# A change to a kernel

A Trainium2 kernel in raw Bass. Each change is traced through the code before it is run; then its result is given, and at the end why.

## The inputs

The reference program's inputs, by name, type and shape:

~~~text
L0_attn_x: float32 [8, 1024, 256]
L0_attn_W_dt: float32 [256, 256]
L0_attn_b_dt: float32 [256]
L0_attn_W_B: float32 [8, 256]
L0_attn_W_C: float32 [8, 256]
L0_attn_A_log: float32 [256, 8]
L0_attn_D_param: float32 [256]
L0_ffn_gate_w: float32 [15, 256]
L0_ffn_fc1_w: float32 [15, 512, 256]
L0_ffn_fc1_b: float32 [15, 512]
L0_ffn_geglu_mult: float32 [15, 256]
L0_ffn_fc2_w: float32 [15, 256, 256]
L0_ffn_fc2_b: float32 [15, 256]
L0_ffn_s_fc1_w: float32 [1024, 256]
L0_ffn_s_fc1_b: float32 [1024]
L0_ffn_s_geglu_mult: float32 [512]
L0_ffn_s_fc2_w: float32 [256, 512]
L0_ffn_s_fc2_b: float32 [256]
~~~

## The kernel

This version passes the check below. Parts that the changes do not touch are left out, as marked.

~~~python
from contextlib import ExitStack
import concourse.bass as bass
from concourse import mybir
F32 = mybir.dt.float32
I32 = mybir.dt.int32
U32 = mybir.dt.uint32
BF16 = mybir.dt.bfloat16
ALU = mybir.AluOpType
ACT = mybir.ActivationFunctionType
AX = mybir.AxisListType
ds = bass.ds
P = 128
# ... lines 13 to 19 left out
SEG = 10
# ... lines 21 to 25 left out
def model_kernel(nc, x, W_dt_t, b_dt, W_bc_t, A_log, D_param, gate_t, fc1_t, fc1_b, mult_t, fc2_t,
                 fc2_b, s_fc1_t, s_fc1_b, s_mult, s_fc2_t, s_fc2_b, out):
    NB, T, D = x.shape
# ... lines 29 to 31 left out
    TOK = NB * T
# ... lines 33 to 40 left out
    GT = 4
    GROUPS = TILES // GT
    def group_rows(t, g):
        return t[ds(g * (GT * P), GT * P), :].rearrange("(p i) d -> p i d", i=GT)
# ... lines 45 to 47 left out
    x_mid = nc.dram_tensor("x_mid", (TOK, D), F32, kind="Internal").ap()
# ... lines 49 to 52 left out
    with ExitStack() as ctx:
        def sb(name, shape, dt=F32):
            return ctx.enter_context(nc.sbuf_tensor(name, shape, dt))
# ... lines 56 to 63 left out
        def wait(eng, signal, count):
            if not isinstance(count, int) or count > 0:
                eng.wait_ge(signal, count)
# ... lines 67 to 87 left out
        def sems(name, n=2):
            return [sem(f"{name}{i}") for i in range(n)]
        bank = ctx.enter_context(nc.psum_tensor("bank", [P, 8, 512], F32))
        arena_x = sb("arena_x", [P, KD * TOK])
        arena_dt = sb("arena_dt", [P, KD * TOK])
        xT = arena_x[:, :].rearrange("p (k t) -> p k t", k=KD)
        dtT = arena_dt[:, :].rearrange("p (k t) -> p k t", k=KD)
        w1 = arena_dt[:, 0:KD * E * 2 * F].rearrange("p (k e f) -> p k (e f)", k=KD, e=E)
        w2 = arena_x[:, 0:KD * E * D].rearrange("p (k e f) -> p k (e f)", k=KD, e=E)
        b1 = arena_x[:, KD * E * D:KD * E * D + E * 2 * F]
# ... lines 98 to 105 left out
        G1 = 10
        group_of = [j * GROUPS // G1 for j in range(G1)]
        group_of += [g for g in range(GROUPS) if g not in group_of]
        def shared_expert(phase_sb, weights, g0, n, to, summed_up=None):
            sh = Memory()
            def sb(name, shape):
                return phase_sb(f"{name}_from{g0}", shape)
            sw1, sb1, sw2, sb2 = weights
            xm = [sb(f"xm{s}", [P, GT, D]) for s in range(2)]
# ... lines 115 to 118 left out
            (xa_turned, xaT_made, gate_done, x_done, gelu_made, glu_made, o_done, bias_in, acc_made) = [sem(name) for name in (
                "xa_turned", "xaT_made", "gate_done", "x_done", "gelu_made", "glu_made", "o_done", "bias_in",
                "acc_made")]
            xa_loaded, xm_loaded, stored = sems("xa_loaded"), sems("xm_loaded"), sems("sh_stored")
            sh.stored = stored
            def load_xa(sp, j, s):
                wait(sp, xa_turned, j - 1)
                sp.dma_start(xa[s][:], group_rows(x_norm, group_of[j + g0])).then_inc(xa_loaded[s], 16)
            def load_xm(sp, j, s):
                if not isinstance(j, int) or j > 1:
                    sp.wait_ge(stored[s], (j - s) * 8)
                sp.dma_start(xm[s][:], group_rows(x_mid, group_of[j + g0])).then_inc(xm_loaded[s], 16)
            def store(sp, j, s):
                if summed_up is None:
                    sp.wait_ge(acc_made, 2 * (j + 1))
                else:
                    summed_up(sp, j)
                sp.dma_start(group_rows(to, group_of[j + g0]), xm[s][:]).then_inc(stored[s], 16)
            def move(sp, j, s):
# ... lines 138 to 141 left out
                load_xm(sp, j, s)
            def move_last(sp):
                for j in (n - 2, n - 1):
                    store(sp, j, j % 2)
                for s in range(2):
                    sp.wait_ge(stored[s], 16 * len(range(s, n, 2)))
            def products(pe, weights_ready):
# ... lines 149 to 170 left out
                def fc2(j, s):
                    pe.wait_ge(glu_made, KS * (j + 1))
                    for p in range(2):
                        wait(pe, acc_made, 2 * (j - 1) + p + 1)
# ... lines 175 to 202 left out
            def glu_part(dve, j, s, i):
# ... lines 204 to 208 left out
                dve.scalar_tensor_tensor(sglu[s][:, i, :], bank[:, 2 * (i % 2) + 1, :], sb1[:, i:i + 1],
                                         sgel[i % 2][:], ALU.add, ALU.mult).then_inc(glu_made, 1)
# ... lines 211 to 213 left out
            def add_out(dve, j, s):
                dve.wait_ge(xm_loaded[s], (j - s) * 8 + 16)
                dve.tensor_tensor(xm[s][:], xm[s][:], sb2[:].unsqueeze(1).to_broadcast([P, GT, D]), ALU.add)\
                   .then_inc(bias_in, 1)
                dve.wait_ge(bias_in, j + 1)
                for p in range(2):
                    dve.wait_ge(o_done, 2 * j + p + 1)
                    dve.tensor_tensor(xm[s][:, 2 * p:2 * p + 2, :], xm[s][:, 2 * p:2 * p + 2, :],
                                      bank[:, 6 + p, :].rearrange("p (i d) -> p i d", i=2), ALU.add)\
                       .then_inc(acc_made, 1)
            sh.load_xm, sh.store, sh.xm, sh.acc_made = load_xm, store, xm, acc_made
# ... lines 225 to 227 left out
        with ExitStack() as part:
            def sb(name, shape, dt=F32):
                return part.enter_context(nc.sbuf_tensor(name, shape, dt))
# ... lines 231 to 237 left out
            def sb(name, shape, dt=F32):
                return weights_part.enter_context(nc.sbuf_tensor(name, shape, dt))
# ... lines 240 to 245 left out
            def sb(name, shape, dt=F32):
                return load_part.enter_context(nc.sbuf_tensor(name, shape, dt))
# ... lines 248 to 251 left out
            stats = [sb(f"stats{s}", [P, GT, 6]) for s in range(2)]
# ... lines 253 to 258 left out
            bc_kept, bc_sent = sem("bc_kept"), sems("bc_sent", 4)
# ... lines 260 to 263 left out
            x_loaded, skip_stored = sems("x_loaded", 4), sems("skip_stored", 4)
# ... lines 265 to 270 left out
            with nc.Block() as block:
                @block.sync
                def _(sp):
                    sp.dma_start(wdt[:], W_dt_t.rearrange("(k p) e -> p k e", p=P)).then_inc(c_loaded, 16)
                    sp.dma_start(wbc[:], W_bc_t.rearrange("(k p) n -> p k n", p=P)).then_inc(c_loaded, 16)
                    sp.dma_start(dbc[:], D_param.partition_broadcast(P)).then_inc(c_loaded, 16)
# ... lines 277 to 279 left out
                    def load(g, c):
                        sp.dma_start(xin[c][:], group_rows(x_rows, g)).then_inc(x_loaded[c], 16)
# ... lines 282 to 286 left out
                    def step(it, c, g):
# ... lines 288 to 290 left out
                        sp.dma_start(group_rows(x_skip, g), xin[c][:]).then_inc(skip_stored[c], 16)
# ... lines 292 to 301 left out
                def _(pool):
# ... lines 303 to 314 left out
                    def rstds(g, s):
# ... lines 316 to 318 left out
                        pool.tensor_scalar(rstd[s][:], meanvar[s][:, :, 1], EPS, None, ALU.add).then_inc(eps_added, 1)
# ... lines 320 to 322 left out
                        pool.tensor_tensor(rstd[s][:], rstd[s][:], minus_half[:].to_broadcast([P, GT]), ALU.pow)\
# ... lines 324 to 327 left out
                    def add_skip(g, c):
                        pool.wait_ge(dx_made, g + 1)
                        pool.tensor_tensor(xin[c][:], xin[c][:], dx[c % 2][:], ALU.add).then_inc(skip_made, 1)
                    def add_log(j, s):
# ... lines 332 to 335 left out
                        pool.tensor_tensor(dt_j, dt_j, mag[s][:], ALU.add).then_inc(sp_made, 1)
# ... lines 337 to 351 left out
                def _(dve):
                    def measure(g, c):
# ... lines 354 to 357 left out
                        for i in range(GT):
                            dve.bn_stats(stats[s][:, i, :], xin[c][:, i, :]).then_inc(stats_made, 1)
# ... lines 360 to 362 left out
                        for i in range(GT):
                            last = dve.bn_aggr(meanvar[s][:, i, :], stats[s][:, i, :])
                        last.then_inc(aggregated, 1)
                    def times_d(g, s):
                        dve.wait_ge(xn_made, g + 1)
                        wait(dve, skip_made, g - 1)
                        dve.tensor_tensor(dx[s][:], xn[s][:], dbc[:].unsqueeze(1).to_broadcast([P, GT, D]), ALU.mult)\
                           .then_inc(dx_made, 1)
                    def positive(j, s):
                        dve.wait_ge(projected, j + 1)
                        settle(dve)
                        for e in range(KD):
                            last = dve.tensor_scalar(dtT[:, e, ds(j * CH, CH)], bank[:, 2 * s + e, :], bdt[:, e:e + 1],
                                                     0.0, ALU.add, ALU.max)
# ... lines 377 to 447 left out
                def _(act):
# ... lines 449 to 456 left out
                    def normalise(g, c):
# ... lines 458 to 462 left out
                        for i in range(GT):
                            last = act.activation(xn[s][:, i, :], xin[c][:, i, :], ACT.Identity, bias=off[s][:, i:i + 1],
# ... lines 465 to 498 left out
            gT = arena_x[:, :].rearrange("p (k b t) -> p k b t", k=KD, b=NB)
            dtT4 = arena_dt[:, :].rearrange("p (k b t) -> p k b t", k=KD, b=NB)
            fast_part = ExitStack()
            def sb(name, shape, dt=F32):
                return fast_part.enter_context(nc.sbuf_tensor(name, shape, dt))
# ... lines 504 to 523 left out
            b_loaded = sems("b_loaded", BUFS)
# ... lines 525 to 529 left out
            acc_loaded, acc_stored = sems("acc_loaded"), sems("acc_stored")
            dt_tanh, dt_made, g_made = sem("dt_tanh"), sem("dt_made"), sem("g_made")
            UNITS = NB * N
            with nc.Block() as block:
                @block.scalar
                def _(act):
# ... lines 536 to 539 left out
                    def make_dt(b):
                        act.wait_ge(dt_tanh, b + 1)
                        act.activation(dtT4[:, :, b, :], dtT4[:, :, b, :], ACT.Identity, bias=dt_mid[:, 0:1],
# ... lines 543 to 555 left out
                    def scale_y(j, q):
                        b, n = j // N, j % N
                        order = ON_ACT.index(q)
                        act.wait_ge(turned, BY_PE * j + q + 1)
                        wait(act, y_summed, BY_ACT * (j - 2) + order + 1)
                        for i, t in enumerate(STEPS[q]):
                            at = (t - 4) * D
                            last = act.activation(scaled[j % 2][:, at:at + D],
# ... lines 564 to 600 left out
                def _(pool):
# ... lines 602 to 604 left out
                    def add_square(j):
                        b, n = j // N, j % N
                        pool.wait_ge(sq_taken, j + 1)
                        if n > 0:
                            wait(pool, sq_made, b * (N - 1) + n - 1)
                            pool.tensor_tensor(sq[b % 2][:], sq[b % 2][:], sq_one[j % 2][:], ALU.add).then_inc(sq_made, 1)
                    times_dt(0, 1)
                    for j in range(UNITS):
                        b, n = j // N, j % N
                        for hf in range(2):
# ... lines 615 to 620 left out
                            pool.tensor_tensor(
                                state[j % STATES][:, :, here], gT[:, :, b, here],
                                b_all[j % BUFS][:, here].unsqueeze(1).to_broadcast([P, KD, TH]), ALU.mult).then_inc(u_made, 1)
# ... lines 624 to 630 left out
                def _(pe):
                    def turn(j, q):
# ... lines 633 to 635 left out
                        elif q == 1:
                            wait(pe, y_added, BY_DVE * j)
                        elif q == 4:
# ... lines 639 to 677 left out
                def _(dve):
# ... lines 679 to 687 left out
                    def scan(j, k):
# ... lines 689 to 691 left out
                        dve.tensor_tensor_scan(h, decay(k), h, 0.0, ALU.mult, ALU.add).then_inc(scanned, 1)
                    def add_y(j, q):
                        b, n = j // N, j % N
                        order = ON_DVE.index(q)
# ... lines 696 to 699 left out
                        for i, t in enumerate(STEPS[q]):
                            last = dve.scalar_tensor_tensor(
                                y_acc[b % 2][:, t, :], bank[:, TURN + (BY_PE * j + q) % 2, i * D:(i + 1) * D],
                                c_tok[:, b * TB + t, n:n + 1], y_acc[b % 2][:, t, :], ALU.mult, ALU.add)
                        last.then_inc(y_added, 1)
                    def take_sum(b):
                        dve.wait_ge(y_summed, BY_ACT * N * (b + 1))
                        flat = y_acc[b % 2][:].rearrange("p t d -> p (t d)")
                        for at, n, which in ((4 * D, 2 * D, SUM), (6 * D, D, SUM_SQ)):
                            dve.tensor_tensor(flat[:, at:at + n], flat[:, at:at + n], bank[:, which, 0:n], ALU.add)\
# ... lines 710 to 731 left out
                def _(sp):
# ... lines 733 to 739 left out
                    def store(b):
                        sp.wait_ge(y_added, (b + 1) * (N * BY_DVE))
                        sp.wait_ge(sum_taken, (b + 1) * BY_ACT)
                        sp.dma_start(rows_of(x_mid, b), halves(y_acc[b % 2])).then_inc(acc_stored[b % 2], 16)
                    def load_b(j):
                        b, n = j // N, j % N
                        wait(sp, u_made, 2 * (j - BUFS + 1))
                        sp.dma_start(b_all[j % BUFS][:], bc_rows[n, b * T:(b + 1) * T].partition_broadcast(P))\
# ... lines 748 to 765 left out
            with nc.If(rescaled > 0):
                nc.all_engine_barrier()
                scan_part = ExitStack()
                def sb(name, shape, dt=F32):
                    return scan_part.enter_context(nc.sbuf_tensor(name, shape, dt))
# ... lines 771 to 782 left out
                z_made, tanh_z, dA_made, scanned = sems("z_made"), sems("tanh_z"), sems("dA_made"), sems("scanned")
# ... lines 784 to 800 left out
                with nc.Block() as block:
# ... lines 802 to 812 left out
                    def _(pool):
                        def body(it, s, seg, L):
                            wait(pool, scanned[s], it)
                            z = rows(dA[s], L)
                            for k in range(KD):
                                last = pool.tensor_tensor(
                                    z[:, k], dtT4[:, k, :, ds(seg * SEG, L)].unsqueeze(1).to_broadcast([P, N, NB, L]),
                                    a_neg[:, k, :].unsqueeze(2).unsqueeze(3).to_broadcast([P, N, NB, L]), ALU.mult)
# ... lines 821 to 860 left out
                    def _(dve):
                        dve.tensor_copy(pick[:], ident[0:2 * N, 0:2 * N].unsqueeze(2).to_broadcast([2 * N, 2 * N, P]))\
# ... lines 863 to 865 left out
                        def body(it, s, seg, L):
                            at = ds(seg * SEG, L)
                            uu, cc = rows(u, L), rows(hc, L)
                            dve.wait_ge(b_spread, seg + 1)
                            for k in range(KD):
                                for half_no in range(2):
                                    n0 = half_no * HN
                                    last = dve.tensor_tensor(
                                        uu[:, k, n0:n0 + HN], gT[:, k, :, at].unsqueeze(1).to_broadcast([P, HN, NB, L]),
# ... lines 875 to 886 left out
                            dve.tensor_tensor(grid(h0), grid(t1), u3[:, :, :, 0], ALU.add).then_inc(h0_made, 1)
# ... lines 888 to 891 left out
                            dve.tensor_reduce(norm2[:], bank[:, 4, 0:W].rearrange("p (r b) -> p b r", r=R), AX.X,
                                              ALU.add).then_inc(norm2_made, 1)
                            dve.wait_ge(norm_made, seg + 1)
                            dve.tensor_scalar(norm[:], norm[:], 1e-8, None, ALU.add).then_inc(eps_in, 1)
# ... lines 896 to 900 left out
                            dve.tensor_tensor(u3[:, :, :, 0], grid(h0), scale[:].unsqueeze(1).to_broadcast([P, R, NB]),
# ... lines 902 to 904 left out
                            dve.tensor_tensor_scan(h[:, 0:W * L], dA[s][:, 0:W * L], u[:, 0:W * L], 0.0, ALU.mult,
                                                   ALU.add).then_inc(scanned[s], 1)
# ... lines 907 to 917 left out
                            for k in range(KD):
                                last = dve.tensor_reduce(gT[:, k, :, at], cc[:, k].rearrange("p n b t -> p b t n"), AX.X,
                                                         ALU.add)
# ... lines 921 to 926 left out
                def sb(name, shape, dt=F32):
                    return turn_part.enter_context(nc.sbuf_tensor(name, shape, dt))
                ycp = sb("ycp", [P, KD, P])
                xs = sb("xs", [P, D])
                x2 = sb("x2", [P, D])
                y_copied, y_turned, xs_loaded, x2_made, x2_stored = (
                    sem("y_copied"), sem("y_turned"), sem("xs_loaded"), sem("x2_made"), sem("x2_stored"))
                with nc.Block() as block:
                    @block.sync
                    def _(sp):
                        def body(i):
# ... lines 938 to 940 left out
                            sp.dma_start(x_mid[ds(i * P, P), :], x2[:]).then_inc(x2_stored, 16)
# ... lines 942 to 959 left out
                    def _(dve):
                        def body(i):
                            dve.wait_ge(xs_loaded, 16 * (i + 1))
                            dve.wait_ge(y_turned, i + 1)
                            wait(dve, x2_stored, 16 * i)
                            dve.tensor_tensor(x2[:], xs[:], bank[:, 0, 0:D], ALU.add).then_inc(x2_made, 1)
                        rounds(dve, TILES, body)
                turn_part.close()
                end_phase()
        with ExitStack() as part:
            def sb(name, shape, dt=F32):
                return part.enter_context(nc.sbuf_tensor(name, shape, dt))
            weight = sb("weight", [P, TILES, TOPK])
            row_i = sb("row_i", [P, TILES, TOPK], I32)
            tile_expert = sb("tile_expert", [1, XT], I32)
            tile_row = sb("tile_row", [P, 2], I32)
            owner = sb("owner", [P, 2])
            b2 = sb("b2", [P, E * D])
            shared_weights = (sb("sw1", [P, KD, 2 * FS]), sb("sb1", [P, 2 * KS]), sb("sw2", [P, KS, D]),
                              sb("sb2", [P, D]))
            sw1, sb1, sw2, sb2 = shared_weights
            route_part = ExitStack()
# ... lines 982 to 988 stand in the diff
            over = arena_x[:, left:left + E * TILES].rearrange("p (e i) -> p e i", e=E)
            all_logits = arena_dt[:, left:left + TILES * (E + 1)].rearrange("p (i e) -> p i e", e=E + 1)
            gate = sb("gate", [P, KD, E])
            xnT = [sb(f"xnT{c}", [P, KD, GN]) for c in range(4)]
            stats = [sb(f"statsb{c}", [P, GT, 6]) for c in range(2)]
            meanvar = [sb(f"meanvarb{c}", [P, GT, 2]) for c in range(4)]
            rstd = [sb(f"rstdb{c}", [P, GT]) for c in range(4)]
            minus_mean = [sb(f"minus_meanb{c}", [P, GT]) for c in range(2)]
            off = [sb(f"offb{c}", [P, GT]) for c in range(4)]
            best = [sb(f"best{c}", [P, GT, 8]) for c in range(2)]
            best_at = [sb(f"best_at{c}", [P, GT, 8], U32) for c in range(2)]
            all_best = sb("all_best", [P, TILES, TOPK])
            best_f = [sb(f"best_f{c}", [P, GT, TOPK]) for c in range(2)]
            spare = late + 6 * GD
            logitT = arena_x[0:E, spare:spare + GN]
            spare += GN
            CHOSEN = GT * TOPK * E
            def chosen_like(at):
                return arena_x[:, at:at + CHOSEN].rearrange("p (i k e) -> p i k e", i=GT, k=TOPK)
# ... lines 1008 to 1010 left out
            earlier = arena_x[:, spare:spare + P]
            spare += P
            taken = [arena_x[:, spare + c * GT * E:spare + (c + 1) * GT * E].rearrange("p (i e) -> p i e", i=GT)
                     for c in range(2)]
            assert spare + 2 * GT * E <= late + E * 2 * F
            seen = [sb(f"seen{c}", [P, GT, E]) for c in range(2)]
            row_f = sb("row_f", [P, GT, E])
            picked = sb("picked", [P, GT, TOPK])
            ek = weight
            z_sum = sb("z_sum", [P, TILES])
            s_sum = z_sum
            first_row = sb("first_row", [P, E])
            ints = sb("ints", [P, TILES * TOPK], I32)
            choice_i = ints[:].rearrange("p (i k) -> p i k", k=TOPK)
            choice_all = sb("choice_all", [P, TILES, TOPK])
            step_f = sb("step_f", [P, TILES])
            two_f = sb("two_f", [P, 2])
            counted = sb("counted", [P, E])
            n_tiles = sb("n_tiles", [P, E])
            tiles_to = sb("tiles_to", [P, E])
            past = sb("past", [P, 2, E])
# ... lines 1032 to 1045 stand in the diff
                "st_made", "ag_made", "ep_made", "mean_turned", "rs_made", "off_made", "xn2_made", "xn2_turned",
                "xnT_made")]
            logits_done, logitT_made, logits_turned, logits_kept, best_made, at_made, index_made = [sem(n) for n in (
                "logits_done", "logitT_made", "logits_turned", "logits_kept", "best_made", "at_made", "index_made")]
            chosen_made, taken_made, seen_made, ranked, rank_read, row_step, rows_made = [sem(n) for n in (
                "chosen_made", "taken_made", "seen_made", "ranked", "rank_read", "row_step", "rows_made")]
            gate_done, x_done, gelu_made, glu_made, o_done, bias_in, acc_made = [sem(n) for n in (
                "gate_done", "x_done", "gelu_made", "glu_made", "o_done", "bias_in", "acc_made")]
            consts_made, earlier_made, pads_made, junk_made, cleared = [sem(n) for n in (
                "consts_made", "earlier_made", "pads_made", "junk_made", "cleared")]
            counts_done, table_step, shift_made, exp_made = [sem(n) for n in (
                "counts_done", "table_step", "shift_made", "exp_made")]
            c_sent = sems("c_sent", 4)
            SLOTS_ALL = G1 * KS
            FIRST, LAST = -4, SLOTS_ALL + 2
            def turn_slot(g):
                return 5 * g // 2 - 3
            def routed_at(q):
                return [g for g in range(GROUPS) if turn_slot(g) == q]
            def last_shared_upto(g):
# ... lines 1066 to 1087 stand in the diff
                    sp.dma_start(sw1[:], s_fc1_t.rearrange("(k p) f -> p k f", p=P)).then_inc(s_loaded, 16)
                    with nc.allow_non_contiguous_dma(reason="small constants, once"):
                        sp.dma_start(sb1[:], s_fc1_b.rearrange("(k p) -> p k", p=P)).then_inc(s_loaded, 16)
                        sp.dma_start(smul[:], s_mult.rearrange("(k p) -> p k", p=P)).then_inc(s_loaded, 16)
                    sp.dma_start(sw2[:], s_fc2_t.rearrange("(k p) f -> p k f", p=P)).then_inc(s_loaded, 16)
# ... lines 1093 to 1114 stand in the diff
                        c = g % 4
                        pool.wait_ge(ag_made, g + 1)
                        wait(pool, xn2_made, g - 3)
                        pool.tensor_scalar(rstd[c][:], meanvar[c][:, :, 1], EPS, None, ALU.add).then_inc(ep_made, 1)
                        pool.wait_ge(ep_made, g + 1)
                        pool.tensor_scalar(minus_mean[c % 2][:], meanvar[c][:, :, 0], -1.0, None, ALU.mult)\
                            .then_inc(mean_turned, 1)
                        pool.tensor_tensor(rstd[c][:], rstd[c][:], minus_half[:].to_broadcast([P, GT]), ALU.pow)\
                            .then_inc(rs_made, 1)
                        pool.wait_ge(mean_turned, g + 1)
                        pool.wait_ge(rs_made, g + 1)
                        pool.tensor_tensor(off[c][:], minus_mean[c % 2][:], rstd[c][:], ALU.mult).then_inc(off_made, 1)
                    def scatter(g):
                        pool.wait_ge(rows_made, g + 1)
                        for t in range(g * GT, (g + 1) * GT):
                            wait(pool, c_sent[t % 4], 48 * (t // 4))
                            for k in range(TOPK):
                                pool.indirect_dma_start(
                                    out=row_table, out_offset=bass.IndirectOffsetOnAxis(ap=row_i[:, t, k:k + 1], axis=0),
# ... lines 1134 to 1164 left out
                def _(pe):
                    def turn(g):
                        pe.wait_ge(xn2_made, g + 1)
                        wait(pe, xnT_made, g)
                        for k in range(KD):
                            for i in range(GT):
                                last = pe.transpose(bank[:, 4 + k, i * P:(i + 1) * P], xn2[g % 2][:, i, k * P:(k + 1) * P],
# ... lines 1172 to 1193 left out
                    def fc1(q):
                        j, i = q // KS, q % KS
                        xT_j = xnT[group_of[j] % 4]
                        pe.wait_ge(xnT_made, group_of[j] + 1)
# ... lines 1198 to 1207 left out
                    def fc2(j, p):
                        pe.wait_ge(glu_made, KS * (j + 1))
                        wait(pe, acc_made, 2 * j + p)
# ... lines 1211 to 1218 left out
                    for q in range(FIRST, LAST):
# ... lines 1220 to 1224 left out
                            turn_logits(g)
                        for g in routed_at(q - 4):
                            rank(g)
                        j, i = q // KS, q % KS
                        if q == 0:
                            pe.wait_ge(s_loaded, 80)
                            pe.wait_ge(s_scaled, 1)
                        if 0 <= q < SLOTS_ALL:
                            fc1(q)
                        if j >= 1 and i < 2:
                            fc2(j - 1, i)
                        if turn_slot(GROUPS - 1) + 5 == q:
                            pe.wait_ge(rank_read, GROUPS)
                            pe.matmul(bank[:, 7, 64:64 + E], ones[:], seen[0][:, 0, :], start=True, stop=True)\
                              .then_inc(counts_done, 1)
                @block.scalar
                def _(act):
                    w1_rows = fc1_t.rearrange("(k p) e f -> p k (e f)", p=P)
                    w2_rows = fc2_t.rearrange("(k p) e d -> p k (e d)", p=P)
# ... lines 1244 to 1255 stand in the diff
                        act.wait_ge(xn2_turned, g + 1)
                        wait(act, logits_done, g - 3)
                        wait(act, x_done, KS * (last_shared_upto(g - 4) + 1))
                        act.activation(xnT[g % 4][:], bank[:, 4:6, :], ACT.Copy).then_inc(xnT_made, 1)
                    def copy_logits(g):
                        act.wait_ge(logits_done, g + 1)
                        wait(act, logits_turned, g)
                        act.activation(logitT, bank[0:E, 3, :], ACT.Copy).then_inc(logitT_made, 1)
                    def gelu(q):
                        i = q % KS
                        act.wait_ge(gate_done, q + 1)
                        wait(act, glu_made, q)
                        act.activation(sgel[:], bank[:, 2 * (q % 2), :], ACT.Gelu,
                                       bias=sb1[:, KS + i:KS + i + 1]).then_inc(gelu_made, 1)
                    def load_b1(m):
                        at = ds(m * B1P, B1P)
                        act.dma_start(b1[:, at], b1_row[at].partition_broadcast(P)).then_inc(w_loaded, 16)
                    act.preload_act_table_set("gelu_and_others")
                    for q in range(FIRST, LAST):
                        for g in routed_at(q):
                            copy_xnT(g)
                        for g in routed_at(q - 1):
                            copy_logits(g)
                        if q == 0:
                            act.wait_ge(s_loaded, 80)
                            act.dma_start(wmul[:], mult_t.rearrange("(k p) e -> p k e", p=P)).then_inc(w2_loaded, 16)
                        if 0 <= q < SLOTS_ALL:
                            gelu(q)
                        for g in routed_at(q + 1):
                            normalise(g)
# ... lines 1286 to 1299 stand in the diff
                            act.wait_ge(logits_turned, GROUPS)
                            act.wait_ge(ranked, GROUPS)
                            act.wait_ge(rows_made, GROUPS)
                            load_b1(3)
                    act.preload_act_table_set("exp_and_others")
                    act.wait_ge(shift_made, 2)
                    act.activation(all_logits[:, :, 0:E], all_logits[:, :, 0:E], ACT.Exp).then_inc(exp_made, 1)
                    act.activation(ek[:], ek[:], ACT.Exp).then_inc(exp_made, 1)
                    act.wait_ge(w_loaded, 16 * W_LOADS)
# ... lines 1309 to 1317 stand in the diff
                            last = dve.bn_aggr(meanvar[g % 4][:, i, :], stats[g % 2][:, i, :])
                        last.then_inc(ag_made, 1)
                    def three_best(g):
                        dve.wait_ge(logits_turned, g + 1)
                        here = slice(g * GT, (g + 1) * GT)
                        dve.tensor_copy(all_logits[:, here, 0:E],
                                        bank[:, 3, 0:GT * (E + 1)].rearrange("p (i e) -> p i e", e=E + 1)[:, :, 0:E])\
                           .then_inc(logits_kept, 1)
                        dve.wait_ge(logits_kept, g + 1)
                        for i in range(g * GT, (g + 1) * GT):
                            dve.max(best[g % 2][:, i % GT, :], all_logits[:, i, :]).then_inc(best_made, 1)
                        dve.wait_ge(best_made, GT * (g + 1))
                        for i in range(g * GT, (g + 1) * GT):
                            last = dve.max_index(best_at[g % 2][:, i % GT, :], best[g % 2][:, i % GT, :], all_logits[:, i, :])
                        last.then_inc(at_made, 1)
                    def choose(g):
                        s, here = g % 2, slice(g * GT, (g + 1) * GT)
                        dve.wait_ge(at_made, g + 1)
                        dve.tensor_copy(all_best[:, here, :], best[s][:, :, 0:TOPK])
                        dve.tensor_copy(best_f[s][:], best_at[s][:, :, 0:TOPK]).then_inc(index_made, 1)
                        dve.wait_ge(index_made, g + 1)
                        wait(dve, row_step, 2 * (g - 1))
                        dve.tensor_tensor(
                            chosen[s], expert_no[:].unsqueeze(1).unsqueeze(2).to_broadcast([P, GT, TOPK, E]),
                            best_f[s][:].unsqueeze(3).to_broadcast([P, GT, TOPK, E]), ALU.is_equal).then_inc(chosen_made, 1)
                        dve.wait_ge(chosen_made, g + 1)
                        wait(dve, ranked, g)
                        dve.tensor_reduce(taken[s], chosen[s].rearrange("p i k e -> p i e k"), AX.X, ALU.add)\
                           .then_inc(taken_made, 1)
                        dve.wait_ge(taken_made, g + 1)
                        for i in range(GT):
                            wait(dve, seen_made, GT * g + i)
                            onto = seen[s][:, i + 1, :] if i + 1 < GT else seen[1 - s][:, 0, :]
                            dve.tensor_tensor(onto, seen[s][:, i, :], taken[s][:, i, :], ALU.add).then_inc(seen_made, 1)
                    def rows(g):
                        s, here = g % 2, slice(g * GT, (g + 1) * GT)
                        dve.wait_ge(ranked, g + 1)
                        dve.tensor_tensor(row_f[:], bank[:, 7, 0:GT * E].rearrange("p (i e) -> p i e", e=E),
                                          first_row[:].unsqueeze(1).to_broadcast([P, GT, E]), ALU.add).then_inc(rank_read, 1)
                        dve.wait_ge(rank_read, g + 1)
                        dve.tensor_tensor(one_row, chosen[s], row_f[:].unsqueeze(2).to_broadcast([P, GT, TOPK, E]),
                                          ALU.mult).then_inc(row_step, 1)
                        dve.wait_ge(row_step, 2 * g + 1)
                        dve.tensor_reduce(picked[:], one_row, AX.X, ALU.add).then_inc(row_step, 1)
                        dve.wait_ge(row_step, 2 * g + 2)
                        dve.tensor_copy(row_i[:, here, :], picked[:]).then_inc(rows_made, 1)
                    def glu(q):
                        j, i = q // KS, q % KS
                        dve.wait_ge(x_done, q + 1)
                        dve.wait_ge(gelu_made, q + 1)
                        wait(dve, o_done, 2 * (j - 1))
                        if q == KS:
                            dve.wait_ge(cleared, 16)
# ... lines 1371 to 1385 stand in the diff
                        dve.tensor_tensor(rows_k, rows_k, wmul[:, k, e0:e1].unsqueeze(2).to_broadcast([P, e1 - e0, D]),
                                          ALU.mult).then_inc(w_scaled, 1)
                    n = [0]
                    def table(ins):
                        ins.then_inc(table_step, 1)
                        n[0] += 1
                        dve.wait_ge(table_step, n[0])
                    def tile_table():
                        dve.wait_ge(counts_done, 1)
                        table(dve.tensor_copy(counted[:], bank[:, 7, 64:64 + E]))
                        table(dve.tensor_tensor(over, counted[:].unsqueeze(2).to_broadcast([P, E, TILES]),
                                                step_f[:].unsqueeze(1).to_broadcast([P, E, TILES]), ALU.is_gt))
                        table(dve.tensor_reduce(n_tiles[:], over, AX.X, ALU.add))
                        table(dve.tensor_tensor_scan(tiles_to[:], ones[:, 0:E], n_tiles[:], 0.0, ALU.mult, ALU.add))
                        table(dve.tensor_tensor(past[:], two_f[:].unsqueeze(2).to_broadcast([P, 2, E]),
                                                tiles_to[:].unsqueeze(1).to_broadcast([P, 2, E]), ALU.is_ge))
                        table(dve.tensor_reduce(owner[:], past[:], AX.X, ALU.add))
                        table(dve.tensor_tensor(skipped[:], past[:], n_tiles[:].unsqueeze(1).to_broadcast([P, 2, E]), ALU.mult))
                        table(dve.tensor_reduce(tiles_ahead[:], skipped[:], AX.X, ALU.add))
                        table(dve.scalar_tensor_tensor(tile_row_f[:], owner[:], float(TILES), two_f[:], ALU.mult, ALU.add))
# ... lines 1406 to 1414 left out
                    for q in range(FIRST, LAST):
                        if q == 0:
                            dve.wait_ge(s_loaded, 80)
                            dve.tensor_tensor(sw2[:], sw2[:], smul[:].unsqueeze(2).to_broadcast([P, KS, D]), ALU.mult)\
# ... lines 1419 to 1424 left out
                        if q == SLOTS_ALL:
# ... lines 1426 to 1428 left out
                            dve.tensor_tensor(ek[:], all_best[:], all_best[:, :, 0:1].to_broadcast([P, TILES, TOPK]),
                                              ALU.subtract).then_inc(shift_made, 1)
                            dve.tensor_tensor(here, here, all_best[:, :, 0:1].to_broadcast([P, TILES, E]), ALU.subtract)\
# ... lines 1432 to 1442 left out
                        if i == 3 and 0 <= j < G1:
                            add_bias(j)
                        if q in (22, 25, 28, 31):
                            dve.wait_ge(w2_loaded, 16 * (1 + W2N))
                            scale_w2((q - 22) // 3)
                    dve.wait_ge(exp_made, 2)
                    table(dve.tensor_reduce(z_sum[:], all_logits[:, :, 0:E], AX.X, ALU.add))
                    table(dve.reciprocal(z_sum[:], z_sum[:]))
                    table(dve.tensor_tensor(ek[:], ek[:], z_sum[:].unsqueeze(2).to_broadcast([P, TILES, TOPK]), ALU.mult))
                    table(dve.tensor_reduce(s_sum[:], ek[:], AX.X, ALU.add))
                    table(dve.tensor_scalar(s_sum[:], s_sum[:], 1e-20, None, ALU.add))
                    table(dve.reciprocal(s_sum[:], s_sum[:]))
                    table(dve.tensor_tensor(weight[:], ek[:], s_sum[:].unsqueeze(2).to_broadcast([P, TILES, TOPK]), ALU.mult))
# ... lines 1456 to 1458 left out
            def sb(name, shape, dt=F32):
                return exp_part.enter_context(nc.sbuf_tensor(name, shape, dt))
# ... lines 1461 to 1477 left out
            xg_loaded, ye_stored = sems("xg_loaded", NB4), sems("ye_stored", NB4)
# ... lines 1479 to 1481 left out
            with nc.Block() as block:
# ... lines 1483 to 1607 left out
                def _(dve):
# ... lines 1609 to 1622 left out
                    def add_bias(c, j):
# ... lines 1624 to 1627 left out
                        dve.tensor_tensor(hid[s][:], bank[:, 2 + s, :], b1[:, ds(e_no * (2 * F), 2 * F)],
                                          ALU.add).then_inc(hid_made, 1)
# ... lines 1630 to 1635 left out
                    def take_y(c, it, j):
# ... lines 1637 to 1639 left out
                        dve.tensor_tensor(ye[c % NB4][:], bank[:, 6 + c % 2, 0:D], b2[:, ds(e_no * D, D)], ALU.add)\
# ... lines 1641 to 1655 left out
            def sb(name, shape, dt=F32):
                return part.enter_context(nc.sbuf_tensor(name, shape, dt))
            G2 = GROUPS - G1
            assert G1 == 2 * (G2 - 1)
            order = [0, 1, 2]
            for j in range(2, G2 - 1):
                order += [2 * j - 1, G1 + j - 2, 2 * j]
            order += [G1 - 1, G1 + G2 - 3, G1 + G2 - 2, G1 + G2 - 1]
            assert sorted(order) == list(range(GROUPS))
            RING = 4
            Y3, TT = GT * TOPK * D, GT * D
            y3 = [arena_x[:, c * Y3:(c + 1) * Y3].rearrange("p (i d) -> p i d", i=GT) for c in range(RING)]
            total = [arena_dt[:, c * TT:(c + 1) * TT].rearrange("p (i d) -> p i d", i=GT) for c in range(RING)]
            y3_loaded, total_loaded, stored = sems("y3_loaded", RING), sems("total_loaded", RING), sems("stored", RING)
            summed = [sem(f"summed{k}") for k in range(TOPK)]
            def place(g):
                return order.index(g)
            def summed_up(eng, j):
                eng.wait_ge(summed[TOPK - 1], GT * (place(G1 + j) + 1))
            sh = shared_expert(sb, shared_weights, G1, G2, out_rows, summed_up)
            with nc.Block() as block:
                @block.sync
                def _(sp):
                    def load(q):
                        g, c = order[q], q % RING
                        wait(sp, summed[TOPK - 1], GT * (q - RING + 1))
                        choices = choice_out[ds(group_of[g] * CH * SLOTS, CH * SLOTS), :]
                        sp.dma_start(y3[c], choices.rearrange("(p i k) d -> p i (k d)", i=GT, k=SLOTS)[:, :, 0:TOPK * D])\
                          .then_inc(y3_loaded[c], 16)
                        if g < G1:
                            wait(sp, stored[g % RING], 16 * (g // RING))
                            sp.dma_start(total[g % RING], group_rows(x_mid, group_of[g])).then_inc(total_loaded[g % RING], 16)
                    def store(g):
                        sp.wait_ge(summed[TOPK - 1], GT * (place(g) + 1))
                        sp.dma_start(group_rows(out_rows, group_of[g]), total[g % RING]).then_inc(stored[g % RING], 16)
                    for q in range(GROUPS):
                        if q >= RING and order[q - RING] < G1:
                            store(order[q - RING])
                        load(q)
                    for q in range(GROUPS - RING, GROUPS):
                        if order[q] < G1:
                            store(order[q])
                    for c in range(RING):
                        sp.wait_ge(stored[c], 16 * len(range(c, G1, RING)))
                @block.gpsimd
                def _(pool):
                    for j in range(2):
                        sh.load_xm(pool, j, j)
                    for j in range(2, G2):
                        sh.store(pool, j - 2, j % 2)
                        sh.load_xm(pool, j, j % 2)
# ... lines 1707 to 1724 left out
                def _(dve):
                    def add_choices(places):
                        for u in places:
                            if u % GT == 0:
# ... lines 1729 to 1731 left out
                                if g < G1:
                                    dve.wait_ge(total_loaded[g % RING], 16 * (g // RING + 1))
                                else:
                                    dve.wait_ge(sh.acc_made, 2 * (g - G1 + 1))
                        for k in range(TOPK):
                            if k:
                                dve.wait_ge(summed[k - 1], places[-1] + 1)
                            for u in places:
                                q, i = u // GT, u % GT
                                g = order[q]
                                onto = total[g % RING] if g < G1 else sh.xm[(g - G1) % 2][:]
                                dve.scalar_tensor_tensor(
                                    onto[:, i, :], y3[q % RING][:, i, k * D:(k + 1) * D],
                                    weight[:, group_of[g] * GT + i, k:k + 1], onto[:, i, :], ALU.mult, ALU.add)\
# ... lines 1746 to 1801 left out
~~~

## The check

Each version is built for the chip and then run in the instruction-level simulator with its race detector on. The run must end, and the outputs must be finite and agree with the reference within bounds. A version can fail by a data race, a semaphore race, a deadlock, NaN or inf, wrong values, a read of memory that it has not written, or a refusal by the build. The simulator fills memory that was never written with NaN and refuses most reads of bytes that still belong to an earlier tile. The race detector takes semaphore waits and drains, with what follows from them, as order. Queue order serves between TensorE's matmuls and transposes, except in the row-tile case below; on another engine it does not order a compute instruction's write after an earlier compute instruction's read, whatever the distance. It also counts as data races, when nothing orders them, two engines on one PSUM bank and 32-partition quadrant, reads included; two matmuls from different row tiles of one tiling mode into one bank and quadrant; and two Pool instructions in which different Q7 cores both read or both write the same 16 partitions, the cores being counted from each operand's start partition. A wait on an engine's compute instruction covers its earlier compute instructions. Most reads of SBUF or PSUM bytes last written under another tensor's name are refused, padding included.

## Change 1, to the kernel above

~~~diff
--- before.py
+++ after.py
@@ -982,7 +982,8 @@
             def sb(name, shape, dt=F32):
                 return route_part.enter_context(nc.sbuf_tensor(name, shape, dt))
             late, GD = KD * E * D, GT * D
-            x2 = [arena_x[:, late + c * GD:late + (c + 1) * GD].rearrange("p (i d) -> p i d", i=GT) for c in range(4)]
+            in_arena = [arena_x[:, late + c * GD:late + (c + 1) * GD].rearrange("p (i d) -> p i d", i=GT) for c in range(4)]
+            in_b2 = [b2[:, c * GD:(c + 1) * GD].rearrange("p (i d) -> p i d", i=GT) for c in range(3)]
             xn2 = [arena_x[:, late + (4 + c) * GD:late + (5 + c) * GD].rearrange("p (i d) -> p i d", i=GT)
                    for c in range(2)]
             left = KD * E * 2 * F
@@ -1032,14 +1033,17 @@
             skipped = sb("skipped", [P, 2, E])
             tiles_ahead = sb("tiles_ahead", [P, 2])
             tile_row_f = sb("tile_row_f", [P, 2])
-            xm = [sb(f"xm{c}", [P, GT, D]) for c in range(2)]
+            x2_own = [sb(f"x2_own{c}", [P, GT, D])[:] for c in range(2)]
+            x2 = [in_arena[2], in_b2[0], in_arena[3], x2_own[0], in_b2[1], x2_own[1], in_b2[2], in_arena[0], in_arena[1]]
             sgel = sb("sgel", [P, GN])
             sglu = [sb(f"sglu{c}", [P, KS, GN]) for c in range(2)]
             smul = sb("smul", [P, KS])
             wmul = sb("wmul", [P, KD, E])
             RPP = (E + 1) * TILES // P
             junk = sglu[1][:].rearrange("p k t -> p (k t)")[:, 0:RPP * P]
-            x2_loaded, xn2_stored, xm_loaded, stored = sems("x2_loaded", 4), sems("xn2_stored"), sems("xm_loaded"), sems("sh_stored")
+            NX = len(x2)
+            assert all(g not in group_of[:G1] for g in range(GROUPS - NX, GROUPS) if g % NX in (1, 4, 6))
+            x2_loaded, xn2_stored, stored = sems("x2_loaded", NX), sems("xn2_stored"), sems("sh_stored", G1)
             gate_loaded, s_loaded, w2_loaded, w_loaded, s_scaled, w_scaled = [sem(n) for n in (
                 "gate_loaded", "s_loaded", "w2_loaded", "w_loaded", "s_scaled", "w_scaled")]
             st_made, ag_made, ep_made, mean_turned, rs_made, off_made, xn2_made, xn2_turned, xnT_made = [sem(n) for n in (
@@ -1066,22 +1070,24 @@
                 return max([j for j in range(G1) if group_of[j] <= g], default=-1)
             W1N, W2N = 8, 4
             W1P, W2P, B1P = E * 2 * F // W1N, E * D // W2N, E * 2 * F // 4
-            W_LOADS = W1N + W2N + 4
+            W_LOADS = W1N + 1 + 4
             EH = (E + 1) // 2
             with nc.Block() as block:
                 @block.sync
                 def _(sp):
                     def load_x2(g):
-                        sp.dma_start(x2[g % 4], group_rows(x_mid, g)).then_inc(x2_loaded[g % 4], 16)
+                        if g - NX in group_of[:G1]:
+                            sp.wait_ge(stored[group_of.index(g - NX)], 16)
+                        elif g >= NX:
+                            sp.wait_ge(xn2_made, g - NX + 1)
+                        sp.dma_start(x2[g % NX], group_rows(x_mid, g)).then_inc(x2_loaded[g % NX], 16)
                     def store_xn2(g):
                         sp.wait_ge(xn2_made, g + 1)
                         sp.dma_start(group_rows(x_norm, g), xn2[g % 2]).then_inc(xn2_stored[g % 2], 16)
-                    def load_xm(j):
-                        wait(sp, stored[j % 2], 16 * (j // 2))
-                        sp.dma_start(xm[j % 2][:], group_rows(x_mid, group_of[j])).then_inc(xm_loaded[j % 2], 16)
-                    def store_xm(j):
+                    def store_sum(j):
                         sp.wait_ge(acc_made, 2 * (j + 1))
-                        sp.dma_start(group_rows(x_mid, group_of[j]), xm[j % 2][:]).then_inc(stored[j % 2], 16)
+                        g = group_of[j]
+                        sp.dma_start(group_rows(x_mid, g), x2[g % NX]).then_inc(stored[j], 16)
                     for g in range(4):
                         load_x2(g)
                     sp.dma_start(gate[:], gate_t.rearrange("(k p) e -> p k e", p=P)).then_inc(gate_loaded, 16)
@@ -1093,22 +1099,21 @@
                     sp.dma_start(sb2[:], s_fc2_b.partition_broadcast(P)).then_inc(s_loaded, 16)
                     sp.wait_ge(junk_made, 1)
                     sp.dma_start(row_table.rearrange("(p r) o -> p (r o)", p=P), junk).then_inc(cleared, 16)
-                    load_xm(0)
-                    load_xm(1)
+                    load_x2(4)
+                    load_x2(5)
                     for q in range(FIRST, LAST):
                         for g in routed_at(q):
                             store_xn2(g)
-                            if g + 4 < GROUPS:
+                            if 6 <= g + 4 < GROUPS:
                                 load_x2(g + 4)
                         j, i = q // KS, q % KS
                         if i == 2 and 1 <= j < G1:
-                            store_xm(j - 1)
-                        if i == 0 and 2 <= j < G1:
-                            load_xm(j)
-                    store_xm(G1 - 1)
+                            store_sum(j - 1)
+                    store_sum(G1 - 1)
                     for s in range(2):
                         sp.wait_ge(xn2_stored[s], 8 * GROUPS)
-                        sp.wait_ge(stored[s], 8 * G1)
+                    for j in range(G1):
+                        sp.wait_ge(stored[j], 16)
                 @block.gpsimd
                 def _(pool):
                     def rstds(g):
@@ -1244,12 +1249,12 @@
                     b1_row, b2_row = fc1_b.rearrange("e f -> (e f)"), fc2_b.rearrange("e d -> (e d)")
                     def normalise(g):
                         c = g % 4
-                        act.wait_ge(x2_loaded[c], 16 * (g // 4 + 1))
+                        act.wait_ge(x2_loaded[g % NX], 16 * (g // NX + 1))
                         act.wait_ge(off_made, g + 1)
                         wait(act, xn2_turned, g - 1)
                         wait(act, xn2_stored[g % 2], 16 * (g // 2))
                         for i in range(GT):
-                            last = act.activation(xn2[g % 2][:, i, :], x2[c][:, i, :], ACT.Identity,
+                            last = act.activation(xn2[g % 2][:, i, :], x2[g % NX][:, i, :], ACT.Identity,
                                                   bias=off[c][:, i:i + 1], scale=rstd[c][:, i:i + 1])
                         last.then_inc(xn2_made, 1)
                     def copy_xnT(g):
@@ -1286,14 +1291,19 @@
                         if q % 2 == 1 and 0 < q < 2 * W2N:
                             at = ds(q // 2 * W2P, W2P)
                             act.dma_start(w2[:, :, at], w2_rows[:, :, at]).then_inc(w2_loaded, 16)
-                            act.dma_start(b2[:, at], b2_row[at].partition_broadcast(P)).then_inc(w_loaded, 16)
                         if q % 2 == 1 and 2 * W2N < q < 2 * W2N + 2 * W1N:
                             at = ds((q // 2 - W2N) * W1P, W1P)
                             act.dma_start(w1[:, :, at], w1_rows[:, :, at]).then_inc(w_loaded, 16)
                         if q == turn_slot(GROUPS - 1) + 2:
                             for s in range(2):
                                 act.wait_ge(xn2_stored[s], 8 * GROUPS)
+                            act.wait_ge(xn2_made, GROUPS)
+                            act.dma_start(b2[:], b2_row.partition_broadcast(P)).then_inc(w_loaded, 16)
+                            act.wait_ge(stored[group_of.index(8)], 16)
                             load_b1(0)
+                        if q == turn_slot(GROUPS - 1) + 4:
+                            act.wait_ge(stored[group_of.index(9)], 16)
+                            act.wait_ge(stored[group_of.index(11)], 16)
                             load_b1(1)
                             load_b1(2)
                         if q == turn_slot(GROUPS - 1) + 5:
@@ -1309,9 +1319,9 @@
                 @block.vector
                 def _(dve):
                     def measure(g):
-                        dve.wait_ge(x2_loaded[g % 4], 16 * (g // 4 + 1))
+                        dve.wait_ge(x2_loaded[g % NX], 16 * (g // NX + 1))
                         for i in range(GT):
-                            dve.bn_stats(stats[g % 2][:, i, :], x2[g % 4][:, i, :]).then_inc(st_made, 1)
+                            dve.bn_stats(stats[g % 2][:, i, :], x2[g % NX][:, i, :]).then_inc(st_made, 1)
                         dve.wait_ge(st_made, GT * (g + 1))
                         wait(dve, off_made, g - 3)
                         for i in range(GT):
@@ -1371,15 +1381,16 @@
                         dve.scalar_tensor_tensor(sglu[j % 2][:, i, :], bank[:, 1, :], sb1[:, i:i + 1], sgel[:],
                                                  ALU.add, ALU.mult).then_inc(glu_made, 1)
                     def add_bias(j):
-                        s = j % 2
-                        dve.wait_ge(xm_loaded[s], 16 * (j // 2 + 1))
-                        dve.tensor_tensor(xm[s][:], xm[s][:], sb2[:].unsqueeze(1).to_broadcast([P, GT, D]), ALU.add)\
+                        g = group_of[j]
+                        dve.wait_ge(xn2_made, g + 1)
+                        dve.tensor_tensor(x2[g % NX], x2[g % NX], sb2[:].unsqueeze(1).to_broadcast([P, GT, D]), ALU.add)\
                            .then_inc(bias_in, 1)
                     def add_out(j, p):
+                        half_of = x2[group_of[j] % NX][:, 2 * p:2 * p + 2, :]
                         dve.wait_ge(bias_in, j + 1)
                         dve.wait_ge(o_done, 2 * j + p + 1)
-                        dve.tensor_tensor(xm[j % 2][:, 2 * p:2 * p + 2, :], xm[j % 2][:, 2 * p:2 * p + 2, :],
-                                          bank[:, 6, :].rearrange("p (i d) -> p i d", i=2), ALU.add).then_inc(acc_made, 1)
+                        dve.tensor_tensor(half_of, half_of, bank[:, 6, :].rearrange("p (i d) -> p i d", i=2), ALU.add)\
+                           .then_inc(acc_made, 1)
                     def scale_w2(m):
                         k, e0, e1 = m // 2, (0, EH)[m % 2], (EH, E)[m % 2]
                         rows_k = w2[:, k, :].rearrange("p (e d) -> p e d", e=E)[:, e0:e1, :]
~~~

### Trace

1. The hunks in order.
 - Hunk 1: `x2` splits into `in_arena` (4 pieces of arena_x) and `in_b2` (3 pieces of b2).
 - Hunk 2: two `xm` tensors become `x2_own`; `x2` is a list of nine; `x2_loaded` has NX semaphores and `stored` has G1; `xm_loaded` goes.
 - Hunk 3: SP code. `W_LOADS`, a wait in `load_x2`, `store_sum` in place of `load_xm`/`store_xm`.
 - Hunk 4: loads 4 and 5 move ahead of the loop; end waits change.
 - Hunk 5: `normalise` indexes by `g % NX`.
 - Hunk 6: ACT loads b2 once, at a late slot; `load_b1(1)` and `load_b1(2)` move two slots later, with new waits.
 - Hunk 7: `measure` indexes by NX.
 - Hunk 8: `add_bias` and `add_out` work in place on x2.

2. Constants. `assert G1 == 2 * (G2 - 1)` gives G2 = 6 and GROUPS = 16, so TILES = 64 and TOK = 8192. A 512-wide bank holds two D, so D = 256, KD = 2, GD = 1024. `hid` takes a bank of 2F = 512. arena_x holds 16384 columns. The spare assertion needs E*512 of at least 6144+512 and more, so E is at least 14; b1's end, E*1024, must fit 16384, and RPP = (E+1)/2 whole makes E odd: 15. The slot `i == 3` fits KS = 4, so SLOTS_ALL = 40 and q runs from -4 to 41. group_of[:10] = 0,1,3,4,6,8,9,11,12,14.

3. Shapes and space. b2 is 3840 columns wide and in_b2 uses 0 to 3071. x2_own takes the bytes xm had. All nine entries are views of shape [128, 4, 256], and DVE, ACT and DMA operands start at partition 0. The assertion on NX tests groups 10, 13 and 15 (slots 1, 4, 6); none is in group_of[:10], so it holds.

4. Slot occupants: 0: groups 0, 9 (in_arena[2]); 1: 1, 10 (b2); 2: 2, 11 (in_arena[3]); 3: 3, 12 (own); 4: 4, 13 (b2); 5: 5, 14 (own); 6: 6, 15 (b2); 7: 7 (in_arena[0]); 8: 8 (in_arena[1]). Each slot is written by its DMA under its own tensor's name before `x2_loaded[g % NX]` admits a reader.

5. Can SP deadlock in `load_x2`? turn_slot gives -3,-1,2,4,7,9,12,14,17,19,22,24,27,29,32,34. Loads 6, 7 and 8 run at q = 2, 4, 7 with no wait on fresh slots. Load 9 at q = 9 needs stored[0], issued at q = 6. Load 10 at 12 needs stored[1], issued at 10. Load 11 at 14 needs xn2_made 3. Load 12 at 17 needs stored[2], issued at 14. Load 13 at 19 needs stored[3], issued at 18. Load 14 at 22 needs xn2_made 6. Load 15 at 24 needs stored[4], issued at 22. Every store stands earlier on SP. Its acc_made comes from shared block j, which uses a group no later than the ones already loaded: store 3 uses group 4, for instance. normalise(13) runs at q = 28, long after its load. No cycle shows.

6. Does a reload overwrite live data? A G1 occupant is last read by its store DMA, and `sp.wait_ge(stored[...], 16)` is that DMA's full count; the Trainium skill's DMA page says only the full 16 means landed. For groups 2 and 5, `xn2_made` covers the ACT reads. The DVE reads in bn_stats come before ag_made, which Pool awaits before off_made, which ACT awaits before normalise. That chain orders them too.

7. In-place sum. `dve.wait_ge(xn2_made, g + 1)` precedes the bias write, so normalise is done with the slot; the bn_stats reads were completed by the same chain. For j = 0 this is xn2_made 1, made near q = -4 against add_bias at q = 3; for j = 9 it is 15, made near q = 31 against q = 39. The value is the same x_mid rows that xm used to load. `bias_in` orders bias before both halves; `acc_made` 2(j+1) orders both before the store. The store to x_mid follows load_x2's read of those rows through x2_loaded.

8. Removed waits. xm_loaded and `load_xm`'s old stored wait served xm and its loads. Did the earlier issue of loads 4 and 5 carry a hidden order? measure(4) rewrites meanvar[0]: `wait(dve, off_made, g - 3)` gives 1, which covers Pool's reads of group 0. For stats[g%2], measure(g-1) waited `st_made` up to GT*g, and a wait on bn_stats(g-1) covers the earlier bn_aggr(g-2). Pool's rstd and off reuse has its own `xn2_made` wait. These survive.

9. b2 load at q = 36. `act.wait_ge(xn2_made, GROUPS)` covers normalise of 10, 13, 15. Were the stores of 1, 4 and 6 finished? SP awaited stored[1], [3] and [4] before loads 10, 13, 15, and ACT awaited those loads' x2_loaded, so yes by chain. The load rewrites all 3840 columns, so expert reads find b2's own bytes.

10. b1 pieces are 1920 columns from late. Piece 0 (0–1919) covers in_arena[0] and most of in_arena[1]: group 7 falls under xn2_made 16, group 8 under stored[5], awaited. Piece 1 (1920–3839) meets groups 8, 9 and 11: stored[6] and [7] awaited at q = 38, and 8 already. Piece 2 (3840–5759) meets in_arena[3] and both xn2: group 11 awaited, xn2_stored 128 awaited at q = 36, and the PE transposes covered by `act.wait_ge(xn2_turned, g + 1)` in copy_xnT(15) at q = 34. Piece 3 touches xn2[1] and the routing scratch, with unchanged waits.

11. Can ACT's wait at q = 38 hang? stored[7] is issued by SP at q = 34 after acc_made 16, which needs fc2(7) at PE slots 32 and 33 and gelu through q = 33. ACT has issued gelu 38 by then. The exact add_out slot on DVE is left out, but it cannot rest on gelu 39 unless it lags six slots, and the store position was already in use.

12. Counts. w_loaded gets 8 for w1 (q = 9 to 23), 1 for b2 and 4 for b1: 13, equal to W_LOADS. stored[j] has one increment of 16 and x2_loaded[s] at most two, the second ordered after the first's waiters. No semaphore race appears. Eleven... correction by addition: x2_loaded grows by 5, stored by 8, xm_loaded loses 2, so 11 net. The phase's printed names plus these stay under the 256 on the core, of which some are reserved; how `sem` recycles between phases is left out.

13. Weighing. The riskiest new access is the b1 and b2 loading over slots still being stored. It is closed by `stored[...]` waits and `act.wait_ge(xn2_made, GROUPS)`. No printed line leaves a fault; the remaining doubt lies in unseen lines and semaphore allocation. The forecast is a pass.

Verdict before the run: it passes the check (chance of passing: 87 in 100).

### Result

The version passed the check. It also gave the right result on a Trainium2 chip.

## Why change 1 passed

A near version failed with a data race:

~~~text
RaceCondition: Single-core race (core 0)
WRITE(arena_x) without proper synchronization with prior op READ(arena_x) that updates sh_stored7_of4 to 16, but this WRITE only waited on sh_stored7_of4 >= 0 since its last clear or decrement (80 increments before that are not counted). Both are SDMA packets (numbered per (queue, engine) ring, over the whole run, in the order their producers registered them): prior is packets on HWDGE queue of SP (qSPDynamicHW) engines 0,1,2,3,4,5,6,7,8,9,10,11,12,13,14,15 (#179 on engine 0); current is packets on HWDGE queue of Activation (qActDynamicHW) engines 0,1,2,3,4,5,6,7,8,9,10,11,12,13,14,15 (#14 on  [cut]
[cut]
~~~

From that version to this one:

~~~diff
--- before.py
+++ after.py
@@ -1035,5 +1035,5 @@
             tile_row_f = sb("tile_row_f", [P, 2])
             x2_own = [sb(f"x2_own{c}", [P, GT, D])[:] for c in range(2)]
-            x2 = [in_arena[0], in_b2[0], in_arena[1], in_arena[2], in_b2[1], in_arena[3], in_b2[2], *x2_own]
+            x2 = [in_arena[2], in_b2[0], in_arena[3], x2_own[0], in_b2[1], x2_own[1], in_b2[2], in_arena[0], in_arena[1]]
             sgel = sb("sgel", [P, GN])
             sglu = [sb(f"sglu{c}", [P, KS, GN]) for c in range(2)]
@@ -1300,5 +1300,9 @@
                             act.wait_ge(xn2_made, GROUPS)
                             act.dma_start(b2[:], b2_row.partition_broadcast(P)).then_inc(w_loaded, 16)
+                            act.wait_ge(stored[group_of.index(8)], 16)
                             load_b1(0)
+                        if q == turn_slot(GROUPS - 1) + 4:
+                            act.wait_ge(stored[group_of.index(9)], 16)
+                            act.wait_ge(stored[group_of.index(11)], 16)
                             load_b1(1)
                             load_b1(2)
~~~

The weakest place is `load_b1`, which writes arena_x from the ACT queue while SP may still be storing sums out of it. b1 starts at `late`; with 1920-column pieces, pieces 1 and 2 cover in_arena[3], which holds group 11. Its `store_sum` is issued at q = 34 and the pieces at q = 38, from different queues. The line that orders them is `act.wait_ge(stored[group_of.index(11)], 16)`, that is, stored[7].

The new x2 order matters as much. Groups 12 and 14, stored at q = 38 and after the loop, sit in x2_own, outside b1.

The near version put group 11 in in_arena[1] and had none of the three stored waits. Its message names exactly this: an ACT DMA writes arena_x after an SP DMA read that raises sh_stored7 to 16, having waited only for 0. Piece 0, at q = 36, is the likely writer. Groups 12 and 14 lay in in_arena[2] and in_arena[3] there, also without a stored wait, and their stores stand at later slots than the loads at q = 36 (not run alone).

The rule is the DMA skill page's: only the full 16 means the DMA has finished, and separate queues give no order. The message applies it.

The trace in hindsight. The forecast was right. Step 10 decided it: it mapped the b1 pieces onto the groups and found stored[5], [6] and [7] awaited, with 7 the one the near version's message names. Step 4 supplied the other half by placing groups 12 and 14 in own slots, though step 10 did not say why that matters. The recounted turn slots, store slots (6, 10, 14, 18, 22, 34), piece bounds, W_LOADS of 13 and net 11 semaphores agree. Step 11 rested on the unseen add_out slot and step 12 on unseen semaphore reuse; the passing run settles both for this version. E = 15 and KS = 4 in step 2 are inferred from printed constraints.

To carry over. When buffers are moved into a region that a later weight load overwrites, map each load piece onto the buffers' last occupants and check for a full wait on each one's final store; buffers stored after the load belong outside that region.
